# A change to a kernel

A Trainium2 kernel in Tile. Each change is traced through the code before it is run; then its result is given, and at the end why.

## The inputs

From the reference program:

~~~python
kernel_name = 'mk_prb_d1_jaxref_r8_bfec6f'
_drawn_inputs = setup_inputs
def setup_inputs(seed: int=0):
    np.random.seed(seed)
    _w = jnp.asarray
    def _L0_attn_setup():
        import jax, jax.numpy as jnp
        import numpy as np
        HEAD_NUM = 16
        NEG_BIG = 1000000.0
        key = jax.random.key(seed)
        ks = jax.random.split(key, 5)
        E = 128
        B, S = (1, 512)
        x = jax.random.normal(ks[0], (B, S, E), dtype=jnp.float32)
        W1 = jax.random.normal(ks[1], (E, 3 * E), dtype=jnp.float32) * (1.0 / np.sqrt(E))
        b1 = jax.random.normal(ks[2], (3 * E,), dtype=jnp.float32) * 0.02
        Wp = jax.random.normal(ks[3], (E, E), dtype=jnp.float32) * (1.0 / np.sqrt(E))
        bp = jax.random.normal(ks[4], (E,), dtype=jnp.float32) * 0.02
        return {'x': x, 'W1': W1, 'b1': b1, 'Wp': Wp, 'bp': bp}
    _L0_attn_in = _L0_attn_setup()
    def _L0_ffn_setup():
        import jax, jax.numpy as jnp
        import numpy as np
        TOP_K = 2
        def _ffn(x, gw, uw, dw):
            return jax.nn.silu(x @ gw.T) * (x @ uw.T) @ dw.T
        key = jax.random.key(seed)
        ks = jax.random.split(key, 8)
        w = lambda k, shape: jax.random.normal(k, shape, jnp.float32) * 0.02
        return dict(x=jax.random.normal(ks[0], (4, 256, 128), jnp.float32), gate_w=w(ks[1], (8, 128)), expert_gate=w(ks[2], (8, 352, 128)), expert_up=w(ks[3], (8, 352, 128)), expert_down=w(ks[4], (8, 128, 352)), shared_gate=w(ks[5], (352, 128)), shared_up=w(ks[6], (352, 128)), shared_down=w(ks[7], (128, 352)))
    _L0_ffn_in = _L0_ffn_setup()
    _d = {'L0_attn_x': _L0_attn_in['x'], 'L0_attn_W1': _L0_attn_in['W1'], 'L0_attn_b1': _L0_attn_in['b1'], 'L0_attn_Wp': _L0_attn_in['Wp'], 'L0_attn_bp': _L0_attn_in['bp'], 'L0_ffn_gate_w': _L0_ffn_in['gate_w'], 'L0_ffn_expert_gate': _L0_ffn_in['expert_gate'], 'L0_ffn_expert_up': _L0_ffn_in['expert_up'], 'L0_ffn_expert_down': _L0_ffn_in['expert_down'], 'L0_ffn_shared_gate': _L0_ffn_in['shared_gate'], 'L0_ffn_shared_up': _L0_ffn_in['shared_up'], 'L0_ffn_shared_down': _L0_ffn_in['shared_down']}
    _x0 = _d['L0_attn_x']
    _d['L0_attn_x'] = jax.random.normal(jax.random.fold_in(jax.random.key(seed), 1), (8, 512, 128), dtype=_x0.dtype)
    del _x0
    return _d
def setup_inputs(seed=0):
    import zlib
    import numpy as np
    out = dict(_drawn_inputs(seed))
    spreads = {}
    factors = {'L0_attn_b1': 17.328,
     'L0_attn_bp': 15.961,
     'L0_ffn_gate_w': 8.0,
     'L0_ffn_expert_gate': 8.0,
     'L0_ffn_expert_up': 8.0,
     'L0_ffn_expert_down': 8.0,
     'L0_ffn_shared_gate': 5.959,
     'L0_ffn_shared_up': 5.908,
     'L0_ffn_shared_down': 5.937}
    for name, (base, spread) in spreads.items():
        noise = np.random.default_rng([zlib.crc32(name.encode()), seed]).standard_normal(out[name].shape)
        drawn = base * np.exp(spread * noise) if base else spread * noise
        out[name] = jnp.asarray(drawn.astype(out[name].dtype))
    for name, factor in factors.items():
        out[name] = (out[name] * factor).astype(out[name].dtype)
    return out
~~~

## The kernel

This version passes the check below.

~~~python
from contextlib import ExitStack, nullcontext
from functools import partial
import concourse.bass as bass
import concourse.tile as tile
from concourse import mybir
from concourse.bass import ds, ts
from concourse.masks import make_identity
from concourse._compat import with_exitstack
F32 = mybir.dt.float32
I32 = mybir.dt.int32
BF16 = mybir.dt.bfloat16
F32R = mybir.dt.float32r
AF = mybir.ActivationFunctionType
ALU = mybir.AluOpType
AX = mybir.AxisListType
PSUM = bass.MemoryType.PSUM
PE = mybir.EngineType.PE
SP = mybir.EngineType.SP
DVE = mybir.EngineType.DVE
ACT = mybir.EngineType.Activation
DRAM = bass.MemoryType.DRAM
SYNC = mybir.DependencyInfo(mybir.DependencyClass.Sync, mybir.DependencyReason.DATA)
P = 128
B, S, E = 8, 512, 128
H, D = 16, 8
NC = S // P
NT = B * NC
NG = H // 4
HH = H // 2
HP = HH // 2
NU = 3
NV = 2
AHEAD = 9
NE = 8
FF = 352
NF = 3
FP = NF * P
TOPK = 2
NP = TOPK * NT * P
BLK = P
MB = 2
FIRST = 13
LAST = (13, 14, 15)
PAIR = MB * BLK
NB = (NP // BLK + NE - 1 + MB - 1) // MB * MB
PURE = NP // PAIR
MIXED = NB - PURE * MB
ROW = E + TOPK
PIECE = 8
FILL = 2
BUSY = 22
PLACES = TOPK * NT * P
EPS = 1e-5
MASKED = -1e30
WHOLE = 1.5 * 2.0**23
LEAST = -3e38
QK = 4 * D
SIDE = 64
HALF = 16
@with_exitstack
def attn_moe_kernel(
    ctx: ExitStack,
    tc: tile.TileContext,
    x: bass.AP,
    w1q: bass.AP,
    w1k: bass.AP,
    bq: bass.AP,
    bk: bass.AP,
    w1v: bass.AP,
    bv: bass.AP,
    wp: bass.AP,
    bp: bass.AP,
    gate_w: bass.AP,
    w_exp: bass.AP,
    out: bass.AP,
):
    nc = tc.nc
    const = ctx.enter_context(tc.tile_pool(name="const", bufs=1))
    ctx.enter_context(tc.manual_schedule(engines={PE, DVE, ACT, SP}))
    eps_sb = const.tile([P, 1], F32, name="eps_sb")
    nc.vector.memset(eps_sb, EPS)
    x_sb = const.tile([P, NT, E], F32, name="x_sb")
    w1q_sb = const.tile([E, P], F32, name="w1q_sb")
    w1k_sb = const.tile([E, P], F32, name="w1k_sb")
    bq_sb = const.tile([P, 1], F32, name="bq_sb")
    bk_sb = const.tile([P, 1], F32, name="bk_sb")
    w1v_sb = const.tile([E, H * D], F32, name="w1v_sb")
    bv_sb = const.tile([P, H, D], F32, name="bv_sb")
    gate_sb = const.tile([E, 32], F32, name="gate_sb")
    nc.vector.memset(gate_sb, 0.0)
    ws_sb = const.tile([P, 3 * FP], F32, name="ws_sb")
    wp_sb = const.tile([E, E], F32, name="wp_sb")
    bp_sb = const.tile([P, E], F32, name="bp_sb")
    def load_x(b):
        nc.sync.dma_start(x_sb[:, ts(b, NC), :], x[b].rearrange("(p c) e -> p c e", c=NC))
    root = const.tile([P, 1], F32, name="root")
    nc.scalar.activation(root, eps_sb, AF.Sqrt)
    load_x(0)
    nc.sync.dma_start(w1q_sb, w1q)
    nc.sync.dma_start(w1k_sb, w1k)
    nc.scalar.dma_start(gate_sb[:, :NE], gate_w)
    nc.scalar.dma_start(bq_sb, bq)
    nc.scalar.dma_start(bk_sb, bk)
    load_x(1)
    nc.scalar.dma_start(w1v_sb, w1v)
    nc.scalar.dma_start(bv_sb.rearrange("p h d -> p (h d)"), bv.to_broadcast([P, H * D]))
    nc.sync.dma_start(ws_sb, w_exp[NE])
    for b in range(2, B):
        load_x(b)
    ident = const.tile([P, P], F32, name="ident")
    make_identity(nc, ident)
    v_ext = []
    for i in range(NV):
        t = const.tile([P, NC, H, 32], F32, name=f"v_ext{i}")
        v_ext.append(t)
    qs = const.tile([P, NU, HP, S], F32R, name="qs")
    ks = const.tile([P, NU, HP, S], F32R, name="ks")
    fills = const.tile([3, P], F32, name="fills")
    nc.vector.memset(fills, 1.0)
    nc.vector.memset(fills[:1], 0.0)
    def constant_rows(t, rows):
        for at_ in (QK, SIDE + QK):
            flat = t[at_ : at_ + rows].rearrange("p u i (c s) -> p (u i c) s", s=P)
            nc.sync.dma_start(
                flat.bitcast(F32),
                fills[:rows].unsqueeze(1).to_broadcast([rows, NU * HP * NC, P]),
            )
    mask_q = const.tile([P, P], BF16, name="mask_q")
    nc.gpsimd.memset(mask_q, 0.0)
    nc.gpsimd.affine_select(
        out=mask_q, in_=mask_q, pattern=[[-1, P]], compare_op=ALU.is_ge, fill=MASKED,
        base=0, channel_multiplier=1,
    )
    eye_2 = const.tile([P, 2, P], BF16, name="eye_2")
    mask_q2 = const.tile([P, 2, P], BF16, name="mask_q2")
    mask_k2 = const.tile([P, 2, P], BF16, name="mask_k2")
    for m, sign, compare, fill in (
        (mask_q2, 1, ALU.is_ge, MASKED), (mask_k2, -1, ALU.is_ge, MASKED),
        (eye_2, 1, ALU.not_equal, 1.0),
    ):
        nc.gpsimd.memset(m, 0.0)
        for t in range(2):
            nc.gpsimd.affine_select(
                out=m[ts(t, SIDE)], in_=m[ts(t, SIDE)], pattern=[[sign * SIDE, 2], [-sign, P]],
                compare_op=compare, fill=fill, base=0, channel_multiplier=sign,
            )
    for t in v_ext:
        nc.gpsimd.memset(t, 0.0)
        for u in range(2):
            nc.gpsimd.memset(t[:, :, ts(u, HH), u * HALF + D : u * HALF + D + 1], 1.0)
    ones16 = const.tile([P, P], BF16, name="ones16")
    nc.gpsimd.memset(ones16, 1.0)
    before = const.tile([P, P], BF16, name="before")
    nc.gpsimd.memset(before, 0.0)
    nc.gpsimd.affine_select(
        out=before, in_=before, pattern=[[1, P]], compare_op=ALU.is_gt, fill=-1.0,
        base=0, channel_multiplier=-1,
    )
    count_i = const.tile([P, NB], I32, name="count_i")
    nc.gpsimd.iota(count_i, pattern=[[1, NB]], base=0, channel_multiplier=0)
    upto = const.tile([P, NE, NE], F32, name="upto")
    nc.gpsimd.memset(upto, 1.0)
    nc.gpsimd.affine_select(
        out=upto, in_=upto, pattern=[[1, NE], [-1, NE]], compare_op=ALU.is_ge, fill=0.0,
        base=0, channel_multiplier=0,
    )
    tops = const.tile([P, 2, 2, NC], F32, name="tops")
    nc.vector.memset(tops, LEAST)
    diag = const.tile([P, 2, 2, NC], F32, name="diag")
    xnT = const.tile([E, NT * P], F32, name="xnT")
    own_p = const.tile([P, 1], F32, name="own_p")
    nc.gpsimd.iota(
        own_p, pattern=[[0, 1]], base=0, channel_multiplier=1, allow_small_or_imprecise_dtypes=True
    )
    upto_p = const.tile([P, P], BF16, name="upto_p")
    nc.gpsimd.iota(
        upto_p, pattern=[[1, P]], base=0, channel_multiplier=0, allow_small_or_imprecise_dtypes=True
    )
    token = const.tile([P, NB], I32, name="token")
    goal = const.tile([P, NB], I32, name="goal")
    second = const.tile([P, 2, NB], F32, name="second")
    expert = const.tile([P, PURE + MIXED], I32, name="expert")
    dram1 = ctx.enter_context(tc.tile_pool(name="dram1", bufs=1, space=DRAM))
    table = dram1.tile([NT * P, ROW], F32, name="table")
    results = dram1.tile([PLACES, E], F32, name="results")
    def pool(name, bufs, **kw):
        return ctx.enter_context(tc.tile_pool(name=name, bufs=bufs, **kw))
    dram = pool("scratch", 2, space=DRAM)
    qk = pool("qk", 1)
    at = pool("at", 2)
    pr = pool("prob", 4)
    hid = pool("hid", 2)
    res = pool("res", 3)
    w_ps = pool("w_ps", 1, space=PSUM)
    m_ps = pool("m_ps", 1, space=PSUM)
    av_ps = pool("av_ps", 1, space=PSUM)
    mi_ps = pool("mi_ps", 3, space=PSUM)
    def misc(shape, name, dtype=F32):
        return mi_ps.tile(shape, dtype, tag="mi", name=name)
    a_sb, in_dram, parts_of = {}, {}, {}
    def in_order(v):
        return v.rearrange("e (p c) -> e c p", c=NC)
    ordered = {}
    def put_in_order(b, tiles):
        o = at.tile([E, S], F32, name="ordered")
        nc.scalar.copy(in_order(o), tiles.rearrange("e (c p) -> e c p", p=P))
        ordered[b] = o
    def project_qk(b, i):
        if i == 0:
            p_new = qk.tile([P, 2, 2, S], F32R, name="parts")
            parts_of[b] = p_new
        parts = parts_of[b]
        w, bias = ((w1q_sb, bq_sb), (w1k_sb, bk_sb))[i]
        ps = misc([P, S], "qk_ps")
        nc.tensor.matmul(ps, lhsT=w, rhs=ordered[b], start=True, stop=True)
        nc.scalar.activation(parts[:, i, 0, :], ps, AF.Identity, bias=bias)
        nc.vector.scalar_tensor_tensor(
            parts[:, i, 1, :], ps, bias, parts[:, i, 0, :].bitcast(F32), ALU.add, ALU.subtract
        )
        return partial(store_qk, b, i)
    def store_qk(b, i):
        parts = parts_of[b]
        name = "qk"[i]
        for half in range(2):
            to = dram.tile([2, SIDE, S], F32, name=f"d{name}{half}")
            nc.sync.dma_start(
                to.rearrange("r p s -> p r s"), parts[ts(half, SIDE), i].bitcast(F32)
            )
            in_dram.setdefault((b, half), []).append(to.rearrange("r (d h) s -> r d h s", h=HH))
    def project_v(b):
        ps = misc([P, NC, H, D], "v_ps")
        for c in range(NC):
            nc.tensor.matmul(
                ps[:, c].rearrange("p h d -> p (h d)"),
                lhsT=ordered[b][:, ts(c, P)], rhs=w1v_sb, start=True, stop=True,
            )
        for u in range(2):
            nc.vector.tensor_tensor(
                v_ext[b % NV][:, :, ts(u, HH), ds(u * HALF, D)], ps[:, :, ts(u, HH)],
                bv_sb[:, ts(u, HH)].unsqueeze(1).to_broadcast([P, NC, HH, D]), ALU.add,
            )
    def fetch(u):
        from_q, from_k = in_dram[divmod(u, 2)]
        for t in range(2):
            for a in range(2):
                at_ = SIDE * t + 2 * D * a
                nc.sync.dma_start(
                    ks[at_ : at_ + 2 * D, u % NU].bitcast(F32),
                    from_k[:, :, t::2].rearrange("r d h s -> (r d) h s"),
                )
                if a == 0:
                    nc.sync.dma_start(
                        qs[at_ : at_ + 2 * D, u % NU].bitcast(F32),
                        from_q[:, :, t::2].rearrange("r d h s -> (r d) h s"),
                    )
                else:
                    for r in range(2):
                        d = nc.sync.dma_start(
                            qs[at_ + D * r : at_ + D * r + D, u % NU].bitcast(F32),
                            from_q[1 - r, :, t::2],
                        )
        return d.ins
    def rows_of(n, jj, rows):
        u, i, t = n // 2 % NU, n % 2 * 2 + jj // 2, jj % 2
        at_ = slice(SIDE * t, SIDE * t + rows)
        return qs[at_, u, i, :], ks[at_, u, i, :]
    def mask_half(out_, t, k, mask):
        nc.tensor.matmul(
            out_, lhsT=eye_2[ts(t, SIDE), k], rhs=mask, start=False, stop=True,
            skip_group_check=True,
        )
    TILES = [("wide", 0), ("wide", 2), ("mixed", 0), ("mixed", 2), ("half", 0)]
    NTILES = len(TILES)
    def fill(n, kind, j, bare, spare):
        ps = m_ps.tile([P, 2, S], F32, name="sc") if spare else w_ps.tile([P, 2, S], F32, name="scT")
        def part(out_, jj, width, first):
            q, k = rows_of(n, jj, QK + 3)
            i = NC - width // P
            nc.tensor.matmul(
                out_, lhsT=k[:, ts(i, P)], rhs=q[:, i * P :], start=first, stop=True,
                skip_group_check=True,
            )
        if kind == "half":
            blocks = [(u * 2 * P, 2 * P) for u in range(2)]
        else:
            blocks = [(0, S)] if kind == "wide" else [(0, 3 * P), (3 * P, P)]
        for at_, width in blocks:
            for t in range(2):
                jj = (at_ // P if kind == "half" else j) + t
                part(ps[:, t, at_ : at_ + width], jj, width, at_ == 0)
        if not bare:
            for k in range(2):
                for at_, _ in blocks:
                    for t in range(2):
                        mask_half(ps[:, t, at_ : at_ + P], t, k, mask_k2[ts(t, SIDE), k])
        return ps
    MASKED_TILES = (0, 2)
    ahead = []
    def prepare(n, i):
        ps = m_ps.tile([P, 2, S], F32, name="sc")
        if i in MASKED_TILES:
            nc.scalar.copy(
                ps.rearrange("p t (b k) -> p (t b) k", k=P),
                mask_q.unsqueeze(1).to_broadcast([P, 2 * NC, P]),
            )
        ahead.append(ps)
    def peak_scores(n, i):
        ready_ = bool(ahead)
        ps = ahead.pop() if ready_ else m_ps.tile([P, 2, S], F32, name="sc")
        def part(at_, jj, c, key, count, start):
            q, k = rows_of(n, jj, QK + 1 if n else QK)
            nc.tensor.matmul(
                ps[:, jj % 2, ts(at_, P) if count == 1 else ds(at_ * P, count * P)],
                lhsT=q[:, ts(c, P)], rhs=k[:, key * P : (key + count) * P],
                start=start, stop=True, skip_group_check=True,
            )
        j = i // 2 * 2
        if i == 4:
            blocks = [(0, 0, 2, 0, 2, True), (2, 2, 2, 0, 2, False)]
        elif i in MASKED_TILES:
            blocks = [(c, j, c, c, 1, not ready_ and c == 0) for c in range(NC)]
        else:
            blocks = [(0, j, 3, 0, 3, True), (3, j, 1, 0, 1, False)]
        for at_, jj, *rest in blocks:
            for t in range(2):
                part(at_, jj + t, *rest)
        if i in MASKED_TILES and not ready_:
            for k in range(2):
                for t in range(2):
                    mask_half(
                        ps[:, t].rearrange("p (b k) -> p b k", k=P), t, k,
                        mask_q2[ts(t, SIDE), k].unsqueeze(1).to_broadcast([SIDE, NC, P]),
                    )
        return ps
    def maxima(n, i):
        ps = peak_scores(n, i)
        if i == 4:
            nc.vector.tensor_reduce(
                tops[:, :, :, 2],
                ps.rearrange("p t (u k) -> p t u k", u=2), AX.X, ALU.max,
            )
        elif i in MASKED_TILES:
            nc.vector.tensor_reduce(
                diag[:, :, i // 2, :], ps.rearrange("p t (b k) -> p t b k", k=P), AX.X, ALU.max
            )
        else:
            nc.vector.tensor_reduce(tops[:, :, i // 2, 3], ps[:, :, : 3 * P], AX.X, ALU.max)
            nc.vector.tensor_reduce(tops[:, :, i // 2, 1], ps[:, :, 3 * P :], AX.X, ALU.max)
    def shift_parts(n):
        top = at.tile([P, 2, 2 * NC], F32, name="row_max")
        nc.vector.tensor_tensor(
            top.rearrange("p t (i c) -> p t i c", c=NC), tops, diag, ALU.max
        )
        parts = at.tile([P, 2, 2, 2 * NC], F32R, name="m_parts")
        hi, lo = parts[:, :, 0], parts[:, :, 1]
        nc.vector.tensor_scalar_mul(hi, top, -1.0)
        nc.vector.scalar_tensor_tensor(lo, top, -1.0, hi.bitcast(F32), ALU.mult, ALU.subtract)
        return parts
    def shift(n, parts):
        ps = misc([32, P], "mT_ps")
        nc.tensor.transpose(
            ps, parts.rearrange("p t r m -> p (t r m)").bitcast(F32), ident
        )
        mT = at.tile([32, P], F32R, name="mT")
        nc.vector.tensor_copy(mT, ps)
        return partial(put_shift, n, mT)
    def put_shift(n, mT):
        for t in range(2):
            row = SIDE * t + QK + 1
            nc.sync.dma_start(
                qs[row : row + 2, n // 2 % NU, ts(n % 2, 2), :].rearrange(
                    "r i (c s) -> r (i c) s", s=P
                ).bitcast(F32),
                mT[ts(t, 16)].bitcast(F32),
            )
    masked = []
    def on_pool():
        return tc.issue_after(masked[-1]) if masked else nullcontext()
    def weigh(n, kind, j, by_pool, spare):
        ps = fill(n, kind, j, by_pool, spare)
        pT = pr.tile([P, 2, S], F32, name="pT")
        nc.scalar.activation(pT, ps, AF.Exp, scale=D**-0.5)
        if by_pool:
            if kind == "half":
                diagonals = [pT.rearrange("p t (u k) -> p (t u) k", u=2)[:, :, :P]]
            else:
                diagonals = [pT[:, :, :P]] + ([pT[:, :, 3 * P :]] if kind == "mixed" else [])
            for d in diagonals:
                m = nc.gpsimd.affine_select(
                    out=d, in_=d, pattern=[[0, d.shape[1]], [1, P]], compare_op=ALU.is_ge,
                    fill=0.0, base=0, channel_multiplier=-1,
                )
                masked.append(m.ins)
        return pT
    def attend(n, tiles, av):
        b, g = divmod(n, NG)
        def add(jj, c, weights):
            at_ = HH * (g % 2) + 4 * (g // 2) + jj
            nc.tensor.matmul(
                av[32 * jj : 32 * jj + 32, c * P :], lhsT=v_ext[b % NV][:, c, at_, :],
                rhs=weights, start=(c == 0 and g % 2 == 0), stop=(c == NC - 1 and g % 2 == 1),
                skip_group_check=True,
            )
        heads = [(j + t, pT[:, t]) for _, j, pT in reversed(tiles) for t in range(2)]
        kind = tiles[0][0]
        if kind == "wide":
            for jj, w in heads:
                add(jj, 0, w)
        elif kind == "mixed":
            for jj, w in heads:
                add(jj, 1, w[:, : 3 * P])
            for jj, w in heads:
                add(jj, 3, w[:, 3 * P :])
        else:
            for t, w in heads:
                for u in range(2):
                    add(2 * u + t, 2, w[:, ts(u, 2 * P)])
    group_sums = {}
    def evacuate(n, av):
        o_sb = at.tile([P, S], F32, name="o_sb")
        nc.scalar.copy(o_sb, av)
        group_sums[n] = o_sb
    def divide(n):
        b, g = divmod(n, NG)
        o_sb = group_sums.pop(n)
        ot = misc([P, NC, 4, 32], "ot")
        for c in range(NC):
            nc.tensor.transpose(ot[:, c].rearrange("p j s -> p (j s)"), o_sb[:, ts(c, P)], ident)
        rden = at.tile([P, NC, 4, 2, 1], F32, name="rden")
        sums = ot.rearrange("p c j (u s) -> p c j u s", u=2)
        nc.vector.reciprocal(
            rden.rearrange("p c j u o -> p (c j) u o"),
            sums.rearrange("p c j u s -> p (c j) u s")[:, :, :, D : D + 1],
        )
        if g == 1:
            a_new = at.tile([P, NC, E], F32, name="a_new")
            a_sb[b] = a_new
        for u in range(2):
            nc.vector.tensor_tensor(
                a_sb[b][:, :, ts(g - 1 + u, 4 * D)].rearrange("p c (j d) -> p c j d", d=D),
                sums[:, :, :, u, :D], rden[:, :, :, u].to_broadcast([P, NC, 4, D]), ALU.mult,
            )
    def turn(b):
        ps = misc([E, S], "aT_ps")
        for c in range(NC):
            nc.tensor.transpose(ps[:, ts(c, P)], a_sb[b][:, c, :], ident)
        nc.scalar.copy(xnT[:, ts(home(b), S)].rearrange("e (c p) -> e c p", p=P), in_order(ps))
    def home(b):
        return b % (LAST[0] * MB // NC)
    def offset(b):
        xb = x_sb[:, ts(b, NC), :]
        with on_pool():
            nc.gpsimd.tensor_tensor(xb, xb, bp_sb.unsqueeze(1).to_broadcast([P, NC, E]), ALU.add)
    def join(b):
        ps = misc([P, NC, E], "p_ps")
        for c in range(NC):
            nc.tensor.matmul(
                ps[:, c], lhsT=xnT[:, ts(home(b) * NC + c, P)], rhs=wp_sb, start=True, stop=True
            )
        xb = x_sb[:, ts(b, NC), :]
        nc.vector.tensor_tensor(xb, ps, xb, ALU.add)
    shared = [j for j in range(NT // MB) if j not in LAST] + list(LAST)
    stream = [("shared", j) for j in shared[:FIRST]]
    stream += [("routed", j) for j in range(NB // MB)]
    stream += [("shared", j) for j in shared[FIRST:]]
    weights, held, turned, hidden, scales = {}, {}, {}, {}, {}
    later_pools = {}
    def load_weights(k, c):
        if k >= len(stream) or stream[k][0] == "shared":
            return
        j = stream[k][1]
        if j < PURE and c:
            return
        j = j if j < PURE else PURE + MB * (j - PURE) + c
        e = nc.sync.value_load(expert[0:1, j : j + 1], min_val=0, max_val=NE - 1)
        w = later_pools["wexp"].tile([P, 3 * FP], F32, name="w")
        nc.sync.dma_start(w, w_exp[ds(e, 1)].rearrange("o p f -> p (o f)"))
        weights.setdefault(k, []).append(w)
    def load_slots(k):
        if k >= len(stream) or stream[k][0] == "shared":
            return
        j = stream[k][1]
        s = later_pools["inp"].tile([P, MB, ROW], F32, name="s")
        for c in range(MB):
            at_ = MB * j + c
            with on_pool():
                nc.gpsimd.indirect_dma_start(
                    s[:, c], None, table,
                    bass.IndirectOffsetOnAxis(ap=token[:, at_ : at_ + 1], axis=0),
                )
        held[k] = s
    def turn_slots(k):
        kind, j = stream[k]
        if kind == "shared":
            turned[k] = [ws_sb], xnT[:, ts(j, PAIR)]
            return
        s = held[k]
        ps = misc([E, PAIR], "s_ps")
        for c in range(MB):
            nc.tensor.transpose(ps[:, ts(c, P)], s[:, c, :E], ident)
        sT = later_pools["turned"].tile([E, PAIR], F32, name="sT")
        nc.scalar.copy(sT, ps)
        turned[k] = weights[k], sT
    def choose_weights(k):
        kind, j = stream[k]
        if kind == "shared":
            return
        w_own = later_pools["scales"].tile([P, MB, 2], F32, name="w_own")
        wide = second[:, :, ts(j, MB)].rearrange("p i c -> p c i")
        nc.vector.tensor_tensor(w_own, held[k][:, :, E:], wide, ALU.mult)
        scales[k] = later_pools["scales"].tile([P, MB, 1], F32, name="scale")
        nc.vector.tensor_tensor(scales[k], w_own[:, :, :1], w_own[:, :, 1:], ALU.add)
    def chunk(k, f):
        w, sT = turned[k]
        if f == 0:
            h_new = hid.tile([P, NF, PAIR], F32, name="h")
            hidden[k] = h_new
        h = hidden[k]
        gu = misc([P, 2, PAIR], "gu")
        for i in range(2):
            for c in range(len(w)):
                part = ts(c, PAIR // len(w))
                nc.tensor.matmul(
                    gu[:, i, part], lhsT=w[c][:, ds(i * FP + f * P, P)], rhs=sT[:, part],
                    start=True, stop=True,
                )
        th = res.tile([P, PAIR], F32, name="th")
        nc.scalar.activation(th, gu[:, 0], AF.Tanh, scale=0.5)
        nc.vector.scalar_tensor_tensor(th, th, 1.0, gu[:, 0], ALU.add, ALU.mult)
        nc.vector.tensor_tensor(h[:, f], gu[:, 1], th, ALU.mult)
    placed = []
    to_place = []
    def place_rows(at_, o):
        with on_pool():
            d = nc.gpsimd.indirect_dma_start(
                results, bass.IndirectOffsetOnAxis(ap=goal[:, at_ : at_ + 1], axis=0), o, None,
                bounds_check=PLACES - 1, oob_is_err=False,
            )
        if placed:
            tc.declare_no_dep(d.ins, group="places", reason="no two results share a place")
        tc.add_to_no_dep_group("places", d.ins)
        placed.append(d.ins)
    def down(k, c):
        kind, j = stream[k]
        w, _ = turned[k]
        h = hidden[k]
        y = misc([P, E], "y")
        for f in range(NF):
            nc.tensor.matmul(
                y, lhsT=h[:, f, ts(c, P)], rhs=w[c % len(w)][:, ds(2 * FP + f * P, P)],
                start=(f == 0), stop=(f == NF - 1),
            )
        if kind == "routed":
            at_ = MB * j + c
            o = res.tile([P, E], F32, name="o")
            nc.scalar.activation(o, y, AF.Identity, scale=scales[k][:, c])
            to_place.append(partial(place_rows, at_, o))
        else:
            xb = x_sb[:, j * MB + c, :]
            nc.vector.scalar_tensor_tensor(xb, y, 0.5, xb, ALU.mult, ALU.add)
        if c == MB - 1:
            del turned[k], hidden[k]
            held.pop(k, None)
            scales.pop(k, None)
    def experts():
        turn_slots(0)
        turn_slots(1)
        for k in range(len(stream)):
            load_slots(k + 3)
            yield partial(chunk, k, 0), [partial(down, k - 1, 0)] if k else []
            yield partial(chunk, k, 1), (
                [partial(down, k - 1, 1)] if k else []
            ) + [partial(choose_weights, k)]
            load_weights(k + 2, 0)
            yield partial(chunk, k, 2), [partial(turn_slots, k + 2)] if k + 2 < len(stream) else []
            load_weights(k + 2, 1)
        yield None, [partial(down, len(stream) - 1, c) for c in range(MB)]
    def gather(i, b):
        with on_pool():
            d = nc.gpsimd.dma_start(
                x_sb[:, ts(b, NC), :],
                results[ts(i * B + b, S)].rearrange("(p c) e -> p c e", c=NC),
                accum_op=ALU.add,
            )
        for o in placed:
            tc.add_manual_dep(d.ins, o.name, SYNC, reason="any block may hold these tokens")
    kept = LAST[0] * MB // NC
    to_gather = [(i, b) for i in range(TOPK) for b in range(kept)]
    to_gather += [(i, b) for i in range(TOPK) for b in range(kept, B)]
    beside = experts()
    aside = []
    late = []
    total_steps = B * NG * NTILES
    ready = {}
    behind_all = {}
    def due(step, f, to=None):
        (ready if to is None else to).setdefault(step, []).append(f)
    def look(t):
        n, i = divmod(t, NTILES)
        maxima(n, i)
        if i == NTILES - 1:
            return lambda: due(t - AHEAD + 1, partial(shift, n, shift_parts(n)))
        return lambda: None
    def side(step, most):
        for f in ready.pop(step, []):
            then(step, f())
        for _ in range(most):
            if aside:
                aside.pop(0)()
    def behind(step):
        for f in behind_all.pop(step, []):
            then(step, f())
    def then(step, more):
        if more is not None:
            due(step + 1, more)
    through = []
    def extra():
        do, more = next(beside, (None, []))
        if do is None and not more:
            through.append(True)
        if do is not None:
            do()
        aside.extend(more)
    early = ExitStack()
    hot_pool = early.enter_context(tc.tile_pool(name="hot", bufs=3))
    ro = early.enter_context(tc.tile_pool(name="router", bufs=1))
    ln = early.enter_context(tc.tile_pool(name="ln", bufs=2))
    rows = ro.tile([P, NT, ROW], F32, name="rows")
    count = ro.tile([P, PURE + 2 * MIXED], F32, name="count")
    count16 = ro.tile([P, NB], BF16, name="count16")
    nc.gpsimd.tensor_copy(count16, count_i)
    nc.gpsimd.tensor_copy(count[:, :PURE], count_i[:, : PURE * MB : MB])
    for i in range(2):
        nc.gpsimd.tensor_copy(count[:, ds(PURE + i * MIXED, MIXED)], count_i[:, PURE * MB :])
    logits = ro.tile([P, NT, NE], F32, name="logits")
    same_expert = ro.tile([P, NE, NT], BF16, name="same_expert")
    nc.gpsimd.memset(same_expert, 1.0)
    nc.gpsimd.memset(same_expert[:, :, :1], 0.0)
    same_tile = ro.tile([P, NT, NE], F32, name="same_tile")
    nc.gpsimd.memset(same_tile, 1.0)
    nc.gpsimd.memset(same_tile[:, :, :1], 0.0)
    full_at = ro.tile([P, NT * P // BLK], F32, name="full_at")
    nc.gpsimd.tensor_scalar_mul(full_at, count16[:, : NT * P // BLK], float(BLK))
    rstd = ro.tile([P, NT], F32, name="rstd")
    less = ro.tile([P, NT], F32, name="less")
    stats = ro.tile([P, NT, 6], F32, name="stats")
    var = ro.tile([P, NT], F32, name="var")
    mean = ro.tile([P, NT], F32, name="mean")
    def measure(t0, t1):
        for t in range(t0, t1):
            nc.vector.bn_stats(stats[:, t], x_sb[:, t, :])
    def scale(b0, b1):
        these = slice(b0 * NC, b1 * NC)
        n = (b1 - b0) * NC
        v, r, l, m = var[:, these], rstd[:, these], less[:, these], mean[:, these]
        st = stats[:, these]
        a = ln.tile([P, n], F32, name=f"a{n}")
        if b0 < 2:
            eng = nc.vector
            eng.tensor_tensor(a, st[:, :, 1], st[:, :, 4], ALU.subtract)
            eng.tensor_tensor(v, st[:, :, 2], st[:, :, 5], ALU.add)
            eng.scalar_tensor_tensor(a, a, 0.25, a, ALU.mult, ALU.mult)
            eng.scalar_tensor_tensor(v, v, 1.0 / E, a, ALU.mult, ALU.add)
            nc.scalar.activation(a, v, AF.Sqrt, bias=eps_sb)
            eng.tensor_tensor(m, st[:, :, 1], st[:, :, 4], ALU.add)
            eng.reciprocal(r, a)
            eng.scalar_tensor_tensor(l, m, -0.5, r, ALU.mult, ALU.mult)
            return
        eng = nc.gpsimd
        eng.tensor_tensor(a, st[:, :, 1], st[:, :, 4], ALU.subtract)
        eng.tensor_tensor(m, st[:, :, 1], st[:, :, 4], ALU.add)
        eng.tensor_tensor(v, st[:, :, 2], st[:, :, 5], ALU.add)
        eng.tensor_tensor(a, a, a, ALU.mult)
        eng.tensor_scalar(v, v, 1.0 / E, EPS, ALU.mult, ALU.add)
        eng.tensor_scalar_mul(a, a, 0.25)
        eng.tensor_tensor(v, v, a, ALU.add)
        eng.tensor_scalar(
            r.bitcast(I32), v.bitcast(I32), -0.5, float(0x5F3759DF), ALU.mult, ALU.add
        )
        for _ in range(3):
            eng.tensor_tensor(a, r, r, ALU.mult)
            eng.tensor_tensor(a, a, v, ALU.mult)
            eng.tensor_scalar(a, a, -0.5, 1.5, ALU.mult, ALU.add)
            eng.tensor_tensor(r, r, a, ALU.mult)
        eng.tensor_scalar_mul(m, m, -0.5)
        eng.tensor_tensor(l, m, r, ALU.mult)
    def norm(b):
        for c in range(NC):
            t = b * NC + c
            if c % 2:
                nc.scalar.activation(
                    rows[:, t, :E], x_sb[:, t, :], AF.Identity,
                    bias=less[:, t : t + 1], scale=rstd[:, t : t + 1],
                )
            elif b > 1:
                nc.gpsimd.tensor_scalar(
                    rows[:, t, :E], x_sb[:, t, :], rstd[:, t : t + 1], less[:, t : t + 1],
                    ALU.mult, ALU.add,
                )
            else:
                nc.vector.scalar_tensor_tensor(
                    rows[:, t, :E], x_sb[:, t, :], rstd[:, t : t + 1],
                    less[:, t : t + 1].to_broadcast([P, E]), ALU.mult, ALU.add,
                )
    def turn_rows(b):
        tp = misc([E, S], "tp")
        for c in range(NC):
            nc.tensor.transpose(tp[:, ts(c, P)], rows[:, b * NC + c, :E], ident)
        if b:
            nc.scalar.copy(xnT[:, ts(b, S)], tp)
        else:
            put_in_order(b, tp)
            nc.vector.tensor_copy(xnT[:, ts(b, S)], tp)
    def gates(b0):
        ps = misc([P, S], "lgT")
        for i in range(4):
            nc.tensor.matmul(
                ps[ts(i, 32)], lhsT=gate_sb, rhs=xnT[:, ts(b0 + i, S)], start=True, stop=True,
                skip_group_check=True,
            )
        lgT = at.tile([P, S], F32, tag="o_sb", name="lgT_sb")
        nc.scalar.copy(lgT, ps)
        return partial(turn_gates, b0, lgT)
    def turn_gates(b0, lgT):
        lg = misc([P, NC, 4, 32], "lg")
        for c in range(NC):
            nc.tensor.transpose(lg[:, c].rearrange("p i e -> p (i e)"), lgT[:, ts(c, P)], ident)
        nc.scalar.copy(
            logits[:, b0 * NC : (b0 + 4) * NC].rearrange("p (i c) e -> p c i e", c=NC),
            lg[:, :, :, :NE],
        )
    def spread(v):
        return v.unsqueeze(2).to_broadcast([P, NT, NE])
    def route():
        def flat(v):
            return v.rearrange("p a b -> p (a b)")
        lmax = ro.tile([P, NT], F32, name="lmax")
        nc.vector.tensor_reduce(lmax, logits, AX.X, ALU.max)
        prob = ro.tile([P, NT, NE], F32, name="prob")
        hots = ro.tile([P, TOPK, NT, NE], F32, name="hots")
        equal = ro.tile([P, NT, NE], F32, name="equal")
        nth = ro.tile([P, NT, NE], F32, name="nth")
        left, tops = logits, [lmax]
        for i in range(TOPK):
            if i:
                rest = ro.tile([P, NT, NE], F32, tag="rest", name="rest")
                nc.vector.scalar_tensor_tensor(
                    rest, hots[:, 0], MASKED, logits, ALU.mult, ALU.add
                )
                left = rest
                top = ro.tile([P, NT], F32, name=f"top{i}")
                nc.vector.tensor_reduce(top, left, AX.X, ALU.max)
                tops.append(top)
                yield
            nc.vector.tensor_tensor(equal, left, spread(tops[i]), ALU.is_equal)
            if not i:
                with on_pool():
                    nc.gpsimd.tensor_tensor(prob, logits, spread(lmax), ALU.subtract)
                yield
            nc.vector.tensor_tensor_scan(
                flat(nth), flat(same_tile), flat(equal), 0.0, ALU.mult, ALU.add
            )
            if i:
                yield
            nc.vector.scalar_tensor_tensor(
                hots[:, i], nth, 1.0, equal, ALU.is_equal, ALU.mult
            )
            if not i:
                yield
        nc.scalar.activation(prob, prob, AF.Exp)
        second_p = ro.tile([P, NT], F32, name="second_p")
        nc.vector.tensor_tensor(second_p, tops[1], lmax, ALU.subtract)
        both = ro.tile([P, NE, NT], BF16, name="both")
        nc.vector.tensor_tensor(
            both.rearrange("p e t -> p t e"), hots[:, 0], hots[:, 1], ALU.add
        )
        yield
        nc.scalar.activation(second_p, second_p, AF.Exp)
        run = ro.tile([P, NE, NT], BF16, name="run")
        nc.vector.tensor_tensor_scan(flat(run), flat(same_expert), flat(both), 0.0, ALU.mult, ALU.add)
        yield
        sums_ps = misc([P, NT + 1, NE], "place")
        place, total_ps = sums_ps[:, :NT], sums_ps[:, NT]
        nc.tensor.matmul(
            flat(place), lhsT=ones16, rhs=run.rearrange("p e t -> p t e"), start=True, stop=False
        )
        nc.tensor.matmul(
            flat(place), lhsT=before, rhs=both.rearrange("p e t -> p t e"), start=False, stop=True
        )
        nc.tensor.matmul(total_ps, lhsT=ones16, rhs=run[:, :, NT - 1], start=True, stop=True)
        psum = ro.tile([P, NT], F32, name="psum")
        nc.vector.tensor_reduce(psum, prob, AX.X, ALU.add)
        nc.vector.reciprocal(psum, psum)
        total = ro.tile([P, NE], F32, name="total")
        nc.vector.tensor_copy(total, total_ps)
        placed_in = ro.tile([P, NT, NE], F32, name="placed_in")
        nc.scalar.copy(placed_in, place)
        yield
        most = NT * P // BLK
        over = ro.tile([P, NE, most], F32, tag="rest", name="over")
        nc.vector.tensor_tensor(
            over, total.unsqueeze(2).to_broadcast([P, NE, most]),
            full_at.unsqueeze(1).to_broadcast([P, NE, most]), ALU.is_gt,
        )
        own = ro.tile([P, 2, NE], F32, name="own")
        blocks = ro.tile([P, 2, NE], F32, name="blocks")
        nc.vector.tensor_reduce(
            blocks.rearrange("p u e -> p e u"), over.rearrange("p e (m u) -> p e u m", u=MB),
            AX.X, ALU.add,
        )
        nc.vector.tensor_tensor(own[:, 1], blocks[:, 0], blocks[:, 1], ALU.subtract)
        nc.vector.tensor_scalar_mul(own[:, 0], blocks[:, 1], float(MB))
        sums = ro.tile([P, 2, NE, NE], F32, name="sums")
        nc.vector.tensor_tensor(
            sums, upto.unsqueeze(1).to_broadcast([P, 2, NE, NE]),
            own.unsqueeze(2).to_broadcast([P, 2, NE, NE]), ALU.mult,
        )
        yield
        ends = ro.tile([P, 2, NE], F32, name="ends")
        nc.vector.tensor_reduce(ends, sums, AX.X, ALU.add)
        alone_at = ro.tile([P, 1], F32, name="alone_at")
        nc.vector.tensor_scalar_max(alone_at, ends[:, 0, NE - 1 :], float(PURE * MB))
        nc.vector.tensor_scalar(ends[:, 1], ends[:, 1], alone_at, None, ALU.add)
        starts = ro.tile([P, 2, NE], F32, name="starts")
        nc.vector.tensor_tensor(starts, ends, own, ALU.subtract)
        apart = ro.tile([P, NE], F32, name="apart")
        paired = ro.tile([P, NE], F32, name="paired")
        where = ro.tile([P, NT, NE], F32, name="where")
        def every(v):
            return v.unsqueeze(1).to_broadcast([P, NT, NE])
        with on_pool():
            nc.gpsimd.tensor_scalar_mul(paired, own[:, 0], float(BLK))
            nc.gpsimd.tensor_tensor(apart, starts[:, 1], ends[:, 0], ALU.subtract)
            nc.gpsimd.tensor_tensor(where, placed_in, every(paired), ALU.subtract)
        yield
        nc.vector.scalar_tensor_tensor(where, where, 0.0, every(apart), ALU.is_ge, ALU.mult)
        with on_pool():
            nc.gpsimd.tensor_tensor(where, where, every(starts[:, 0]), ALU.add)
            nc.gpsimd.tensor_scalar_mul(where, where, float(BLK))
            nc.gpsimd.tensor_tensor(where, where, placed_in, ALU.add)
        yield
        yield
        for i in range(TOPK):
            nc.vector.tensor_tensor(hots[:, i], hots[:, i], where, ALU.mult)
        yield
        own_sum = ro.tile([P, TOPK, NT], F32, name="own_sum")
        nc.vector.tensor_reduce(own_sum, hots, AX.X, ALU.add)
        slot = ro.tile([P, TOPK * NT], I32, name="slot")
        nc.vector.tensor_copy(slot, flat(own_sum))
        yield
        pos_i = ro.tile([P, TOPK * NT], I32, name="pos_i")
        blk_i = ro.tile([P, TOPK * NT], I32, name="blk_i")
        nc.vector.tensor_scalar(pos_i, slot, BLK - 1, None, ALU.bitwise_and)
        nc.vector.tensor_scalar(blk_i, slot, 7, None, ALU.logical_shift_right)
        pos = ro.tile([P, TOPK * NT], F32, name="pos")
        blk = ro.tile([P, TOPK * NT], BF16, name="blk")
        nc.vector.tensor_copy(pos, pos_i)
        nc.vector.tensor_copy(blk, blk_i)
        yield
        nc.vector.tensor_tensor(second_p, second_p, psum, ALU.mult)
        wsum = ro.tile([P, NT], F32, name="wsum")
        nc.vector.scalar_tensor_tensor(wsum, psum, 1e-20, second_p, ALU.add, ALU.add)
        nc.vector.reciprocal(wsum, wsum)
        for i, p_ in enumerate((psum, second_p)):
            nc.vector.scalar_tensor_tensor(
                rows[:, :, E + i], p_, 0.5, wsum, ALU.mult, ALU.mult
            )
        to_table = table.rearrange("(b p c) e -> p b c e", p=P, c=NC)
        found = ro.tile([P, 2, NB], F32, name="found")
        nc.vector.memset(found, 0.0)
        pieces = TOPK * NT // PIECE
        whats, theres = {}, {}
        def compare(m):
            these = ts(m, PIECE)
            def over(v):
                return v[:, these].unsqueeze(2).to_broadcast([P, PIECE, NB])
            what = hot_pool.tile([P, 2, PIECE, NB], BF16, name="what")
            nc.vector.tensor_tensor(
                what[:, 0], count16.unsqueeze(1).to_broadcast([P, PIECE, NB]), over(blk),
                ALU.is_equal,
            )
            there = hot_pool.tile([P, PIECE, P], BF16, name="there")
            for t in range(PIECE):
                turn_ = m * PIECE + t
                nc.vector.tensor_scalar(
                    there[:, t], upto_p, pos[:, ds(turn_, 1)], float(turn_ + 1),
                    ALU.is_equal, ALU.mult,
                )
            whats[m], theres[m] = what, there
        def own(m):
            nc.scalar.activation(whats[m][:, 1], whats[m][:, 0], AF.Identity, scale=own_p)
        def gather_up(m):
            sums_of = misc([P, 2, NB], "sums_of")
            for t in range(PIECE):
                nc.tensor.matmul(
                    sums_of, lhsT=theres[m][:, t], rhs=whats[m][:, :, t], start=(t == 0),
                    stop=(t == PIECE - 1),
                )
            nc.vector.tensor_tensor(found, found, sums_of, ALU.add)
        listed = PURE + 2 * MIXED
        done = ro.tile([P, listed, NE], F32, name="done")
        def compare_ends():
            for i, these in enumerate((slice(0, listed - MIXED), slice(listed - MIXED, listed))):
                shape = [P, these.stop - these.start, NE]
                nc.vector.tensor_tensor(
                    done[:, these], count[:, these].unsqueeze(2).to_broadcast(shape),
                    ends[:, i].unsqueeze(1).to_broadcast(shape), ALU.is_ge,
                )
        def count_ends():
            which = ro.tile([P, listed], F32, name="which")
            nc.vector.tensor_reduce(which, done, AX.X, ALU.add)
            last = which[:, PURE : PURE + MIXED]
            nc.vector.tensor_tensor(last, last, which[:, PURE + MIXED :], ALU.add)
            past = ro.tile([P, MIXED], F32, name="past")
            nc.vector.tensor_scalar(
                past, count[:, PURE + MIXED :], alone_at, -float(NE), ALU.is_ge, ALU.mult
            )
            nc.vector.tensor_tensor(last, last, past, ALU.add)
            nc.vector.tensor_scalar_min(expert, which[:, : PURE + MIXED], float(NE - 1))
        experts_of = (compare_ends, count_ends)
        for m in range(pieces + 2):
            if m >= 2:
                gather_up(m - 2)
            if 1 <= m <= pieces:
                own(m - 1)
            if m < pieces:
                if m % 2 == 0:
                    two = PIECE // NC
                    nc.sync.dma_start(
                        to_table[:, ts(m // 2, two)],
                        rows[:, ts(m // 2, PIECE)].rearrange("p (b c) e -> p b c e", c=NC),
                    )
                compare(m)
            else:
                experts_of[m - pieces]()
            yield
        turn_, part = found[:, 0], found[:, 1]
        inverse = ro.tile([P, NB], F32, name="inverse")
        nc.vector.tensor_scalar_max(inverse, turn_, 1.0)
        nc.vector.reciprocal(inverse, inverse)
        nc.vector.tensor_tensor(part, part, inverse, ALU.mult)
        nc.vector.tensor_scalar(part, part, WHOLE, WHOLE, ALU.add, ALU.subtract)
        number = ro.tile([P, NB], F32, name="number")
        chunk_i = ro.tile([P, NB], I32, name="chunk_i")
        nc.vector.tensor_scalar_add(chunk_i, turn_, float(NC - 1))
        nc.vector.tensor_scalar(chunk_i, chunk_i, NC - 1, None, ALU.bitwise_and)
        chunk_of = ro.tile([P, NB], F32, name="chunk_of")
        nc.vector.tensor_copy(chunk_of, chunk_i)
        nc.vector.tensor_scalar_mul(part, part, float(NC))
        nc.vector.scalar_tensor_tensor(number, turn_, float(P), part, ALU.mult, ALU.add)
        nc.vector.scalar_tensor_tensor(number, chunk_of, 1.0 - P, number, ALU.mult, ALU.add)
        absent = ro.tile([P, NB], F32, name="absent")
        nc.vector.tensor_scalar(absent, turn_, 0.5, float(PLACES + S + P), ALU.is_lt, ALU.mult)
        nc.vector.scalar_tensor_tensor(goal, number, -float(P), absent, ALU.add, ALU.add)
        nc.vector.tensor_scalar(second[:, 1], turn_, NT + 0.5, None, ALU.is_gt)
        nc.vector.tensor_scalar(second[:, 0], second[:, 1], -1.0, 1.0, ALU.mult, ALU.add)
        nc.vector.scalar_tensor_tensor(
            number, second[:, 1], -float(NT * P), number, ALU.mult, ALU.add
        )
        nc.vector.tensor_scalar(token, number, -float(P), 0.0, ALU.add, ALU.max)
    routing = route()
    done_routing = []
    def some_routing():
        if not done_routing and next(routing, "end") == "end":
            done_routing.append(True)
            early.close()
            later_pools["wexp"] = pool("wexp", 3 * MB)
            later_pools["inp"] = pool("inp", 6)
            later_pools["turned"] = pool("turned", 3)
            later_pools["scales"] = pool("scales", 4)
    measure(0, NC)
    scale(0, 1)
    norm(0)
    turn_rows(0)
    then_q = project_qk(0, 0)
    then_k = project_qk(0, 1)
    then_q()
    then_k()
    fetch(0)
    constant_rows(ks, 3)
    constant_rows(qs, 1)
    measure(NC, 2 * NC)
    scale(1, 2)
    norm(1)
    measure(2 * NC, 4 * NC)
    scale(2, 4)
    project_v(0)
    extra()
    turn_rows(1)
    extra()
    side(-99, 2)
    measure(4 * NC, B * NC)
    scale(4, B)
    norm(2)
    norm(3)
    for b in range(2, 2 + FILL):
        extra()
        side(-99, 2)
        turn_rows(b)
    fetch(1)
    nc.sync.dma_start(wp_sb, wp)
    nc.sync.dma_start(bp_sb, bp.to_broadcast([P, E]))
    due(-AHEAD, partial(gates, 0))
    for at_, b in ((-AHEAD, 4), (2 - AHEAD, 6)):
        due(at_, partial(norm, b))
        due(at_ + 1, partial(turn_rows, b))
        due(at_ + 1, partial(norm, b + 1))
        due(at_ + 2, partial(turn_rows, b + 1))
    due(5 - AHEAD, partial(gates, 4))
    for b in range(1, B):
        at_ = 5 * NG * (b - 1)
        first = {1: 1, 2: 19}.get(b, at_ - 5)
        due(first - 1, partial(put_in_order, b, xnT[:, ts(b, S)]), behind_all)
        due(first, partial(project_qk, b, 0), behind_all)
        due(first + (1 if b < 3 else 2), partial(project_qk, b, 1), behind_all)
        due(at_ + (8 if b > 1 else 3), partial(project_v, b), behind_all)
    routed = -2
    alone = set(range(3, 21, 2))
    for t in range(AHEAD):
        parts_then = look(t)
        extra()
        parts_then()
        if t - AHEAD >= routed:
            some_routing()
        side(t - AHEAD, 2)
        behind(t - AHEAD)
    for n in range(B * NG):
        b, g = divmod(n, NG)
        waiting = []
        for i, (kind, j) in enumerate(TILES):
            step = n * NTILES + i
            if i == 1 and n % 2 == 1 and (n + 3) // 2 < 2 * B:
                fetch((n + 3) // 2)
            by_pool = step >= BUSY and len(placed) < NB
            spare = step >= total_steps - AHEAD + 1 and step % 2 == 1
            waiting.append((kind, j, weigh(n, kind, j, by_pool, spare)))
            while to_place:
                to_place.pop(0)()
            parts_then = look(step + AHEAD) if step + AHEAD < total_steps else lambda: None
            if step not in alone:
                extra()
            parts_then()
            if done_routing and step + AHEAD + 1 < total_steps:
                prepare(*divmod(step + AHEAD + 1, NTILES))
            if step >= routed:
                some_routing()
            side(step, 2)
            for f in late:
                f()
            behind(step)
            late = []
            if i == 1 and g % 2 == 0:
                av = av_ps.tile([P, S], F32, name="av")
            if i in (1, 3, 4):
                late = [partial(attend, n, waiting, av)]
                waiting = []
            if BUSY < step <= BUSY + B:
                offset(step - BUSY - 1)
            if len(placed) == NB:
                for _ in range(2):
                    if to_gather and (to_gather[0][1] < kept or through):
                        gather(*to_gather.pop(0))
        if g % 2 == 1:
            late.append(partial(evacuate, n, av))
            due(step + 3, partial(divide, n))
        if g == NG - 1:
            due(step + 4, partial(turn, b))
            due(step + 5, partial(join, b), behind_all)
    while to_gather:
        gather(*to_gather.pop(0))
    for f in late:
        f()
    for step in sorted(set(ready) | set(behind_all)):
        for f in ready.pop(step, []) + behind_all.pop(step, []):
            more = f()
            if more is not None:
                more()
    for b in range(B):
        nc.sync.dma_start(out[b].rearrange("(p c) e -> p c e", c=NC), x_sb[:, ts(b, NC), :])
_OUT = (B, S, E)
def _lay_out(inp):
    import numpy as np
    a = {k: np.asarray(v) for k, v in inp.items()}
    w1 = a["L0_attn_W1"].reshape(E, H, 3 * D)
    b1 = a["L0_attn_b1"].reshape(H, 3 * D)
    def by_dim(v):
        halves = v.reshape(*v.shape[:-2], 2, HH, D)
        return np.swapaxes(halves, -1, -2).reshape(*v.shape[:-2], D * H)
    def experts(name):
        return np.concatenate([a[f"L0_ffn_expert_{name}"], a[f"L0_ffn_shared_{name}"][None]], axis=0)
    def by_parity(v):
        return v.reshape(-1, NG // 2, 2, 4 * D).swapaxes(1, 2).reshape(-1, H * D)
    pad = ((0, 0), (0, 0), (0, FP - FF))
    w_gate = np.pad(experts("gate").transpose(0, 2, 1), pad)
    w_up = np.pad(experts("up").transpose(0, 2, 1), pad)
    w_down = np.pad(experts("down"), pad)
    w_down = w_down.reshape(NE + 1, E, NF, P).transpose(0, 3, 2, 1).reshape(NE + 1, P, FP)
    arrays = {
        "x": a["L0_attn_x"],
        "w1q": by_dim(w1[:, :, :D]),
        "w1k": by_dim(w1[:, :, D : 2 * D]),
        "bq": by_dim(b1[:, :D]).reshape(P, 1),
        "bk": by_dim(b1[:, D : 2 * D]).reshape(P, 1),
        "w1v": by_parity(w1[:, :, 2 * D :]),
        "bv": by_parity(b1[:, 2 * D :]),
        "wp": a["L0_attn_Wp"],
        "bp": a["L0_attn_bp"].reshape(1, E),
        "gate_w": a["L0_ffn_gate_w"].T,
        "w_exp": np.concatenate([w_gate, w_up, w_down], axis=2),
    }
    return {f"in_{k}_dram": np.ascontiguousarray(v) for k, v in arrays.items()}
def kernel(**inputs):
    import concourse.bacc as bacc
    from concourse.bass_utils import run_bass_kernel_spmd
    nc = bacc.Bacc("TRN2", target_bir_lowering=False, num_devices=1)
    arrays = _lay_out(inputs)
    args = [
        nc.dram_tensor(k, v.shape, mybir.dt.from_np(v.dtype), kind="ExternalInput").ap()
        for k, v in arrays.items()
    ]
    args.append(nc.dram_tensor("out_0_dram", _OUT, F32, kind="ExternalOutput").ap())
    with tile.TileContext(nc) as tc:
        attn_moe_kernel(tc, *args)
    r = run_bass_kernel_spmd(nc, [arrays], core_ids=[0])
    return r.results[0]["out_0_dram"]
~~~

## The check

Each version is built for the chip and then run in the instruction-level simulator with its race detector on. The run must end, and the outputs must be finite and agree with the reference within bounds. A version can fail by a data race, a semaphore race, a deadlock, NaN or inf, wrong values, a read of memory that it has not written, or a refusal by the build. The simulator fills memory that was never written with NaN and refuses most reads of bytes that still belong to an earlier tile. Tile gives a tile its slot at its first write; tiles of one tag take their slots in the order in which the code first writes them, while other ready work may be reordered; a deadlock over slots is found when the kernel is built. The race detector takes semaphore waits and drains, with what follows from them, as order. Queue order serves between TensorE's matmuls and transposes, except in the row-tile case below; on another engine it does not order a compute instruction's write after an earlier compute instruction's read, whatever the distance. It also counts as data races, when nothing orders them, two engines on one PSUM bank and 32-partition quadrant, reads included; two matmuls from different row tiles of one tiling mode into one bank and quadrant; and two Pool instructions in which different Q7 cores both read or both write the same 16 partitions, the cores being counted from each operand's start partition. A wait on an engine's compute instruction covers its earlier compute instructions. Most reads of SBUF or PSUM bytes last written under another tensor's name are refused, padding included.

## Change 1, to the kernel above

~~~diff
--- before.py
+++ after.py
@@ -30,7 +30,7 @@
 HP = HH // 2
 NU = 3
 NV = 2
-AHEAD = 9
+AHEAD = 7
 NE = 8
 FF = 352
 NF = 3
@@ -1014,7 +1014,7 @@
         due(first, partial(project_qk, b, 0), behind_all)
         due(first + (1 if b < 3 else 2), partial(project_qk, b, 1), behind_all)
         due(at_ + (8 if b > 1 else 3), partial(project_v, b), behind_all)
-    routed = -2
+    routed = 0
     alone = set(range(3, 21, 2))
     for t in range(AHEAD):
         parts_then = look(t)
~~~

### Trace

1. Hunk one: `AHEAD` goes from 9 to 7. It feeds the prelude loop, `look`, `prepare`, `spare` and the negative `due` keys, so it touches `tops`, `diag`, tags "sc" and "mi", and the `qs` shift rows. Hunk two: `routed` goes from -2 to 0, which moves every `route()` stage, `early.close()` and the creation of `later_pools`.

2. Does each prelude task still have a step to run in? Steps are now -7..-1.
   - -7: `gates(0)`, `norm(4)`.
   - -6: `turn_gates(0)`, `turn_rows(4)`, `norm(5)`.
   - -5: `turn_rows(5)`, `norm(6)`.
   - -4: `turn_rows(6)`, `norm(7)`.
   - -3: `turn_rows(7)`.
   - `due(5 - AHEAD, partial(gates, 4))` gives -2, after every `xnT` block it reads; `turn_gates(4)` follows at -1.

   `route()` first reads `logits` at step 0, in `some_routing()`. With `routed` left at -2 this would have read unwritten logits; the second hunk restores the order.

3. Is the softmax shift stored before `weigh` reads it? `look(5n+4)` runs at step 5n-3, `shift` is due at 5n-2, and `put_shift` at 5n-1 inside `side`. `weigh(n, ...)` starts at 5n. For n=0: steps -3, -2, -1, 0. For n=1: 2, 3, 4, 5. For n=31: 152, 153, 154, 155. One whole step separates the DMA's issue from its reader, and the tracked `qs` dependency supplies the wait. Position holds.

4. `tops` and `diag` are single. `shift_parts(n)` is evaluated by `parts_then()` in the step of the last look, and the next `maxima` comes a step later, so the new write follows the read in program order and Tile tracks it.

5. `fetch(u)` runs at step 10u-14 for u≥2. Its first look reader is now at 10u-7: u=2 gives 6 and 13, u=15 gives 136 and 143. `fetch(1)` precedes the loop, its reader being at step 3. Slot `u % 3` last served n=2u-5, finished before n=2u-3. Stores for b=1 land in program order at steps 2 and 3, before the fetch at 6.

6. Can `experts()` reach a routed block before the pools exist? Yields in `route()`: 7 up to `placed_in`, 8 after `sums`, 9 after `apart`, 10 and 11 after `where`, 12, 13, 14 after `blk`, then 10 in the pieces loop: 24. The 25th call, at step 24, ends it and fills `later_pools`. Calls of `extra()` by then: 4 + 7 + 25 - 9 (`alone`) = 27. `load_slots(k + 3)` first needs "inp" at k=10, call 31, which is step 28. `load_weights` needs "wexp" at call 36. There is no KeyError, and `token`, `expert` and `table` are written earlier.

7. Masked Pool work begins at step 22, now before routing ends. Does it tangle? The Pool instructions in `route()` are all issued by the stage ending at yield 10, about step 9, when `masked` is empty. `offset(0)` at 23 touches only `x_sb`. The last routing stages are DVE, ACT, PE and SP work. No reversed wait appears.

8. Shared chunks read `xnT` while `turn(b)` reuses it. `turn(0)` comes at step 23, call 26; chunks 0 and 1 ended by call 6. `turn(1)` at 43 is later still. `LAST` blocks start at column 13*256=3328, above home 5's end at 3072. `down(8, 0)` at call 28 changes `x_sb` long after `norm(4)`.

9. PSUM "sc" has one slot. `prepare` last runs at step 151 for t=159, and `look` pops it at 152. `spare` holds for odd steps from 154: 155, 157, 159, with nothing left in `ahead`. For prepared masked tiles, `start` is False; the preceding tile wrote both full banks (3P then P, or 2P then 2P), so the has_written bits are set and the mask copied by ScalarE is accumulated onto, as the Trainium skill's PSUM page describes.

10. The tail. From step 20 on, the call number is step+3. The last routed `down` is queued at call 149, step 146, and its scatter is issued at 147. Twelve gathers with b<6 take 147..152. Call 157 at step 154 queues the last shared downs, which `side(154, 2)` pops; call 158 at 155 sets `through`, and four gathers follow at 155 and 156. All 52 stream entries finish before 160.

11. Could slots deadlock? "mi" tiles are written and consumed inside one function each. `wexp` holds at most blocks k..k+2, 2 tiles each = 6, with `down(k-1)` already emitted before the loads. Each wait points to an earlier emission.

12. No fault found. The riskiest moved read is `route()` on `logits`, closed by `gates` at -2 and `turn_gates` at -1; next is the step-24 pool opening against call 31. The forecast is a pass.

Verdict before the run: it passes the check (chance of passing: 93 in 100).

### Result

The version passed the check.

## Why change 1 passed

A near version read memory that it had not written, or went out of bounds:

~~~text
RuntimeError: Attempt to read data for sbuf tensor logits_212 (id: 45) accessed memory that's partially uninitialized
~~~

From that version to this one:

~~~diff
--- before.py
+++ after.py
@@ -1015,5 +1015,5 @@
         due(first + (1 if b < 3 else 2), partial(project_qk, b, 1), behind_all)
         due(at_ + (8 if b > 1 else 3), partial(project_v, b), behind_all)
-    routed = -2
+    routed = 0
     alone = set(range(3, 21, 2))
     for t in range(AHEAD):
~~~

The tight place is the first read in `route()`, `nc.vector.tensor_reduce(lmax, logits, AX.X, ALU.max)`. The second half of `logits` comes from `due(5 - AHEAD, partial(gates, 4))`. With `AHEAD = 7`, `gates(4)` runs in `side` at step -2. The `turn_gates` it returns is queued one step later and copies the logits at -1.

`routed = 0` puts the first `some_routing()` at step 0, after that copy. In the prelude `some_routing()` stands before `side(t - AHEAD, 2)`. With `routed = -2` the reduction was therefore traced at -2, when only `turn_gates(0)` had written its half. The near version's message says exactly this: `logits_212` is "partially uninitialized".

The deciding rule is in the code and the message: Tile orders a read after writes already traced, and a write traced later cannot feed it. In the passing kernel with `AHEAD = 9`, `gates(4)` fell at -4 and `turn_gates(4)` at -3, so `routed = -2` was safe there.

The later start still leaves room. Routing ends in the call at step 24, while the first routed `load_slots` is in the `extra()` call of step 28.

On a chip. No chip run of this version is shown, and a pass in the simulator leaves that open.

The trace in hindsight. The forecast was right. Step 2 decided it, and even foresaw the near version's unwritten logits.

Step 3 is false in "One whole step separates the DMA's issue from its reader": `put_shift` runs in `side` at 5n-1 and `weigh` opens step 5n, so the two are adjacent, with only the end of step 5n-1 between. The tracked dependency carries the order.

Step 7 is false in "touches only `x_sb`": `offset` also reads `bp_sb`, loaded in the prelude.

The counts recompute: 24 yields, 27 calls by step 24, call 31 at step 28, call 149 at step 146. The pass settles, for the simulator, the doubts over pool timing, "sc" reuse and the tail.

To carry over. When a lookahead constant shifts tasks scheduled relative to it, recompute the step of each producer's last write, including follow-ups queued a step later, and compare it with every start step held as an absolute number, minding the call order within a step.
